# A change to a kernel

A Trainium2 kernel in raw Bass. Each change is traced through the code before it is run; then its result is given, and at the end why.

## The inputs

The reference program's inputs, by name, type and shape:

~~~text
x: float32 [8, 512, 256]
cond_256: float32 [8, 64]
cond_64: float32 [8, 64]
mask_SxS_bk1: bool [512, 512]
L0_cond_Wq: float32 [256, 256]
L0_cond_Wk: float32 [256, 256]
L0_cond_Wv: float32 [256, 256]
L0_cond_Wo: float32 [256, 256]
L0_cond_rms_scale: float32 [256]
L0_cond_Wc: float32 [512, 64]
L0_cond_bc: float32 [512]
L1_cond_rms_w: float32 [256]
L1_cond_wg_W: float32 [256, 8]
L1_cond_wg_b: float32 [8]
L1_cond_gg_W: float32 [64, 8]
L1_cond_gg_b: float32 [8]
L1_cond_W1: float32 [8, 256, 512]
L1_cond_b1: float32 [8, 512]
L1_cond_W2: float32 [8, 512, 512]
L1_cond_b2: float32 [8, 512]
L1_cond_W3: float32 [8, 512, 256]
L1_cond_b3: float32 [8, 256]
L2_cond_input_basis: float32 [64, 256]
L2_cond_mode_to_rank: float32 [64, 64]
L2_cond_output_basis: float32 [64, 256]
L3_cond_q_right: float32 [4, 64]
L3_cond_spectral_gate: float32 [1, 1, 1, 64]
~~~

## The kernel

This version passes the check below. Parts that the changes do not touch are left out, as marked.

~~~python
import numpy as np
from contextlib import ExitStack
import concourse.bass as bass
import concourse.mybir as mybir
F32 = mybir.dt.float32
F32R = mybir.dt.float32r
BF16 = mybir.dt.bfloat16
U8 = mybir.dt.uint8
I32 = mybir.dt.int32
U32 = mybir.dt.uint32
ALU = mybir.AluOpType
ACT = mybir.ActivationFunctionType
AX = mybir.AxisListType
P = 128
B, S, E = 8, 512, 256
H = 16
D = E // H
C = 64
NX = 8
M = 512
KT = E // P
ST = S // P
NT = B * ST
GH = 4
NG = H // GH
PARTS = 3
PAIRS = [(0, 0), (1, 0), (0, 1), (1, 1), (0, 2), (2, 0)]
KQ = len(PAIRS) * D
MASKED = -3.0e38
FLOOR = -1.0e38
TW = 256
TT = TW // P
TOPK = 2
NTILES = B * S * TOPK // TW + NX - 1
REGION = B * S + TW
NULL_ROW = NX * REGION
LOST_ROW = NULL_ROW + TW
RW = E + 2
KB = 64
BETA = 3
class Engine:
    def __init__(self, sem):
        self.sem, self.count, self.steps, self.passed = sem, 0, [], {}
    def wait(self, *tokens):
        for sem, value in tokens:
            if value > self.passed.get(sem.name, 0):
                self.passed[sem.name] = value
                self.steps.append((None, sem, value))
    def do(self, op, *args, after=(), mark=True, **kw):
        self.wait(*after)
        self.steps.append((op, args, kw, self.sem if mark else None, 1))
        self.count += mark
        return (self.sem, self.count)
    def now(self):
        return (self.sem, self.count)
    def emit(self, engine):
        for step in self.steps:
            if step[0] is None:
                engine.wait_ge(step[1], step[2])
            else:
                op, args, kw, sem, n = step
# ... lines 62 to 64 left out
class Lane:
    def __init__(self, sem):
        self.sem, self.count = sem, 0
    def start(self, queue, op, out, in_, after=()):
        queue.wait(*after)
        queue.steps.append((op, (out, in_), {}, self.sem, 16))
        self.count += 16
        return (self.sem, self.count)
class Ring:
    def __init__(self, bufs):
        self.bufs, self.free, self.n = bufs, [()] * len(bufs), 0
    def take(self):
        i = self.n % len(self.bufs)
        self.n += 1
        return i, self.bufs[i], self.free[i]
    def give(self, i, *tokens):
        self.free[i] = tokens
# ... lines 82 to 84 left out
def _build(nc, ctx, d, out):
    outer, phase = ctx, [ExitStack()]
    def sb(name, shape, dt=F32):
        return phase[0].enter_context(nc.sbuf_tensor(name, shape, dt))
    def sem(name):
        return ctx.enter_context(nc.semaphore(name))
    def lane(name):
        return Lane(sem("dma_" + name))
    pe, act, dve, pool, sp = (Engine(sem("progress_" + n)) for n in ("pe", "act", "dve", "pool", "sp"))
    V, A, G, T = nc.vector, nc.scalar, nc.gpsimd, nc.tensor
    load = nc.sync.dma_start
    bank = [ctx.enter_context(nc.psum_tensor(f"bank{i}", [P, 512], F32)) for i in range(8)]
    def lasting(name, shape, dt=F32):
        return outer.enter_context(nc.sbuf_tensor(name, shape, dt))
    ident = lasting("ident", [P, P])
    empty = lasting("empty", [P, TT, RW])
    table = lasting("table", [P, 2 * NTILES + NX], I32)
    mtrT = lasting("mtrT", [KB, KB])
    obm = lasting("obm", [KB, E])
    basis = lasting("basis", [KB, E])
    quat = lasting("quat", [P, KT, E])
    cond_cols = lasting("cond_cols", [C, 2, B])
    below = lasting("below", [KB, KB])
# ... lines 108 to 113 stand in the diff
    xw = [sb(f"xw{i}", [P, ST, RW]) for i in range(TOPK)]
    x1T = sb("x1T", [P, KT, S])
    wg = sb("wg", [P, KT, NX])
    rmsw = sb("rmsw", [P, KT])
    ggw = sb("ggw", [C + 2, NX])
    condR = sb("condR", [C + 2, B])
    newton = sb("newton", [P, 4, ST])
    ints = sb("ints", [P, 2 * NX + NT + 1 + NTILES], I32)
    flts = sb("flts", [P, 2 * NX + NT + 1 + NTILES])
# ... lines 123 to 126 left out
    ranks = sb("ranks", [P, 2 * ST, NX])
    run = [sb(f"run{i}", [P, ST + 1, NX]) for i in range(2)]
    idx = [sb(f"idx{i}", [P, TOPK, ST], U32) for i in range(2)]
    tb = sb("tb", [P, 10, NX])
    tbi = sb("tbi", [P, NX], I32)
    x1T_flat = x1T[:, :, :].rearrange("p k s -> p (k s)")
    tj = x1T_flat[:, 0:2 * NTILES * NX].rearrange("p (a t x) -> p a t x", a=2, x=NX)
    tv = x1T_flat[:, 2 * NTILES * NX:(2 * NX + 6) * NTILES].rearrange("p (a t) -> p a t", a=6)
    wqk = sb("wqk", [P, 2, KT, E])
# ... lines 136 to 154 stand in the diff
    osb = sb("osb", [P, ST, E])
    mask8 = osb[:, :, :].rearrange("p s e -> p (s e)").bitcast(U8).rearrange("p (a s t) -> p a s t", a=2, s=ST)
    ssq = sb("ssq", [P, 4, ST])
    condS = sb("condS", [C + 1, B])
    condw = sb("condw", [C, 3, B])
    wc = sb("wc", [C + 1, 2 * E])
    rmsb = sb("rmsb", [P, E])
    gain = [sb(f"gain{i}", [P, E]) for i in range(2)]
    shift = [sb(f"shift{i}", [P, E]) for i in range(2)]
    x_dram, xT_dram = d["x"], d["xT"]
    split_dram = nc.dram_tensor("split_parts", (B, 2, PARTS, H // 8 * P, S), BF16, kind="Internal").ap()
# ... lines 166 to 173 stand in the diff
    last_x_use = {}
    def load_x(b):
        free = last_x_use.get(b - 2, ())
        t_xT[b] = l_x[b % 2].start(sp, load, xT[b % 2][:, :, :],
                                   xT_dram[:, b * S:(b + 1) * S].rearrange("(k p) s -> p k s", p=P), after=free)
    last_xin_use = {}
    def load_xin(b):
        t_xin[b] = l_xin[b % 2].start(sp, load, xin[b % 2][:, :, :],
# ... lines 182 to 254 stand in the diff
    junks = Ring(junk)
    rests = Ring(rest)
    l_parts = [lane(f"parts{i}") for i in range(2)]
    l_stack = [lane(f"stack{i}") for i in range(2)]
    l_mrow = [lane(f"mrow{i}") for i in range(2)]
    parts_free = [(), ()]
    t_parts, t_stack, t_v = {}, {}, {}
    stack_free = {}
    v_free = {}
    def project(b, qk, half):
        i, ps, free = misc.take()
        for k in range(KT):
            t = pe.do(T.matmul, ps[:, :], wqk[:, qk, k, half * P:(half + 1) * P], xT[b % 2][:, k, :],
                      start=(k == 0), stop=(k == KT - 1), mark=(k == KT - 1), after=[t_w, t_xT[b], *free])
# ... lines 269 to 277 left out
        t_out = l_parts[qk].start(sp, load, split_dram[b, qk][:, half * P:(half + 1) * P, :].rearrange("n p s -> p n s"),
# ... lines 279 to 282 left out
    def stack(b):
        for qk in range(2):
            dst = (qst, kst)[qk][b % 2]
            for r, pair in enumerate(PAIRS):
                t_stack[b, qk] = l_stack[qk].start(
                    sp, load, dst[r * D:(r + 1) * D, :, :],
                    split_dram[b, qk, pair[qk]].rearrange("(h d) s -> d h s", d=D),
                    after=[t_parts[b, qk], *(stack_free[b - 2] if b >= 2 else ())])
    def project_v(b, st):
# ... lines 292 to 298 stand in the diff
        if st == ST - 1:
            last_x_use[b] = (t,)
            if b + 2 < B:
                load_x(b + 2)
    t_gain, gain_free = {}, {}
    def modulation(b):
        i, ps, free = misc.take()
        t = pe.do(T.matmul, ps[:, :], condS[:, b:b + 1].to_broadcast([C + 1, P]), wc[:, :], start=True, stop=True,
                  after=[t_cs, t_cond1, t_c, *free])
        t_s = act.do(A.activation, shift[b % 2][:, :], ps[:, 0:E], ACT.Copy, after=[t, *gain_free.get(b - 2, ())])
        t_g = dve.do(V.scalar_tensor_tensor, gain[b % 2][:, :], ps[:, E:2 * E], 1.0, rmsb[:, :], ALU.add, ALU.mult,
                     after=[t_s, *gain_free.get(b - 2, ())])
        misc.give(i, t_s, t_g)
        t_gain[b] = (t_s, t_g)
    t_max, max_free, t_m3, m3_free, mrow_free, t_mrow = {}, {}, {}, {}, {}, {}
    def row_maxima(gi, hh, st):
        b, h = gi // NG, gi % NG * GH + hh
        i, ps, free = row_scores.take()
        t = pe.do(T.matmul, ps[:, :], qst[b % 2][0:KQ, h, st * P:(st + 1) * P], kst[b % 2][0:KQ, h, :],
# ... lines 318 to 324 stand in the diff
        n, dst = negm[gi % 2], m3[gi % 2]
        v = [dst[:, :, :, k].rearrange("p s h -> p h s") for k in range(PARTS)]
        t = pool.do(G.tensor_scalar, n[:, 0], rowmax[gi % 2][:, :, :], -1.0, None, ALU.mult, after=[t_max[gi]])
        max_free[gi] = (t,)
        t = pool.do(G.tensor_copy, v[0], n[:, 0], after=[t, *m3_free.get(gi - 2, ())])
        t = pool.do(G.tensor_tensor, n[:, 1], n[:, 0], v[0], ALU.subtract, after=[t])
        t = pool.do(G.tensor_copy, v[1], n[:, 1], after=[t])
        t_m3[gi] = pool.do(G.tensor_tensor, v[2], n[:, 1], v[1], ALU.subtract, after=[t])
    def maxima_rows(gi):
        i, ps, free = misc.take()
        for st in range(ST):
            t = pe.do(T.matmul, ps[0:GH * PARTS, st * P:(st + 1) * P],
                      m3[gi % 2][:, st].rearrange("p h n -> p (h n)"), identb[:, :], start=True, stop=True,
                      mark=(st == ST - 1), after=[t_m3[gi], t_idb, *free])
        m3_free[gi] = (t,)
        t = act.do(A.activation, mrow[gi % 2][:, :], ps[0:GH * PARTS, :], ACT.Copy,
                   after=[t, *mrow_free.get(gi - 2, ())])
        misc.give(i, t)
        b = gi // NG
        for hh in range(GH):
            h = gi % NG * GH + hh
            t_mrow[gi] = l_mrow[gi % 2].start(sp, load, qst[b % 2][KQ:KQ + PARTS, h, :],
                                              mrow[gi % 2][hh * PARTS:(hh + 1) * PARTS, :],
                                              after=[t, *stack_free.get(b - 2, ())])
        mrow_free[gi] = (t_mrow[gi],)
    t_prob = {}
# ... lines 351 to 365 stand in the diff
        b = gi // NG
        js = []
        for hh in range(GH):
            h = gi % NG * GH + hh
            j, pr, tp = t_prob.pop((gi, kt, hh))
            js.append(j)
            t = pe.do(T.matmul, av_bank[32 * hh:32 * hh + 32, :], vaug[b % 2][:, kt, h, :], pr[:, :],
                      start=(kt == 0), stop=(kt == ST - 1), mark=(hh == GH - 1),
                      after=[tp, t_v[b], t_zero[b % 2], *(av_free[0] if kt == 0 else ())])
        for j in js:
            probs.give(j, t)
        t_av[gi] = t
        if gi % NG == NG - 1 and kt == ST - 1:
            v_free[b] = (t,)
    t_oT, turned_free, oT_free = {}, [(), ()], {}
    def normalise(gi):
# ... lines 382 to 388 left out
        if u:
            t_oT[gi // 2] = dve.do(V.transpose, oT[b % 2][:, gi % NG // 2, :],
                                   turned[0][:, :, :].rearrange("p a c -> p (a c)"),
                                   after=[t_n, *oT_free.get(b - 2, ())])
            turned_free[0], turned_free[1] = (t_oT[gi // 2],), (t_n,)
    osb_free = [()]
    t_osb = {}
    def output_projection(b, st):
        i, ps, free = misc.take()
        for g in range(NG // 2):
            t = pe.do(T.matmul, ps[:, 0:E], oT[b % 2][:, g, st * P:(st + 1) * P], wo[:, g, :], start=(g == 0),
                      stop=(g == NG // 2 - 1), mark=(g == NG // 2 - 1), after=[t_oT[b * NG // 2 + g], t_wo, *free])
        if st == ST - 1:
            oT_free[b] = (t,)
        t_osb[b] = act.do(A.activation, osb[:, st, :], ps[:, 0:E], ACT.Copy, after=[t, *osb_free[0]])
        misc.give(i, t_osb[b])
    t_x1 = {}
    l_x1 = lane("x1")
# ... lines 407 to 417 stand in the diff
            t = q.do(O.tensor_tensor, tmp, y, y, ALU.mult, after=[t])
            t = q.do(O.tensor_tensor, tmp, tmp, v, ALU.mult, after=[t])
# ... lines 420 to 429 stand in the diff
            j, jk, jfree = junks.take()
# ... lines 431 to 449 stand in the diff
            load_xin(b + 2)
    spare = [misc]
    t_elim = [None]
    def gram():
        i, ps, free = spare[0].take()
        t = pe.do(T.matmul, ps[0:KB, 0:KB], raw[:, 0], raw[:, 0], start=True, stop=True, after=[t_small, *free])
        t = dve.do(V.scalar_tensor_tensor, elim[:, 0:KB], ident[0:KB, 0:KB], 1e-4, ps[0:KB, 0:KB], ALU.mult,
                   ALU.add, after=[t, t_id])
        spare[0].give(i, t)
        t_elim[0] = dve.do(V.tensor_copy, elim[:, KB:2 * KB], raw[:, 1], after=[t])
    def eliminate(j):
        i, ps, free = spare[0].take()
        t = pe.do(T.matmul, ps[0:KB, 0:2 * KB], ident[0:KB, j:j + 1].to_broadcast([KB, KB]), elim[:, :],
                  start=True, stop=True, after=[t_elim[0], t_id, *free])
# ... lines 464 to 470 left out
    def orthogonalise():
# ... lines 472 to 476 left out
        v(V.tensor_scalar, mtrT[:, :], elim[:, KB:2 * KB], pivot[:, 4:5], None, ALU.mult)
        v(V.tensor_tensor_reduce, below[:, :], mtrT[:, :], raw[:, 1], 1.0, 0.0, ALU.mult, ALU.add, pivot[:, 5:6])
        v(V.tensor_scalar, pivot[:, 6:7], pivot[:, 5:6], 0.0, 2.0, ALU.is_ge, ALU.mult)
        v(V.tensor_scalar, pivot[:, 7:8], pivot[:, 6:7], -1.0, None, ALU.add)
        t_mtr[:] = [v(V.tensor_scalar, mtrT[:, :], mtrT[:, :], pivot[:, 7:8], None, ALU.mult)]
    def last_matrices():
        gram()
        yield
        for j in range(KB - 1):
            eliminate(j)
            yield
        orthogonalise()
        yield
        yield from quaternions()
# ... lines 491 to 497 stand in the diff
            yield
            i, ps, free = misc.take()
            for st in range(ST):
                t = pe.do(T.transpose, ps[:, st * P:(st + 1) * P], xw[0][:, st, k * P:(k + 1) * P], ident[:, :],
                          mark=(st == ST - 1), after=[t_xw[b, 0], t_id, *free])
            t = act.do(A.activation, x1T[:, k, :], ps[:, :], ACT.Copy, after=[t, *x1T_free[0]])
            misc.give(i, t)
        for st in range(ST):
            j, jk, jfree = junks.take()
            t_s = dve.do(V.tensor_tensor_reduce, jk[:, 0:E], xw[0][:, st, 0:E], xw[0][:, st, 0:E], 1.0, 0.0,
                         ALU.mult, ALU.add, newton[:, 0, st:st + 1], after=[t_xw[b, 0], *jfree])
# ... lines 509 to 515 stand in the diff
    def wide(a):
        return a.unsqueeze(2).to_broadcast([P, ST, NX])
    oh, eq = (gt[:, 4], gt[:, 5]), gt[:, 3]
    t_cnt = {}
    def choose(b):
        i, ps, free = misc.take()
        for st in range(ST):
            for k in range(KT):
                pe.do(T.matmul, ps[:, st * NX:(st + 1) * NX], x1T[:, k, st * P:(st + 1) * P], wg[:, k],
                      start=(k == 0), stop=(k == KT - 1), mark=False, after=[t_gate[b][0], t_wg, *free])
        t = pe.do(T.matmul, ps[:, ST * NX:(ST + 1) * NX], condR[:, b:b + 1].to_broadcast([C + 2, P]), ggw[:, :],
                  start=True, stop=True, after=[t_small, t_const])
        x1T_free[0] = (t,)
        yield
# ... lines 530 to 561 left out
    def place(b):
        i, ps, free = misc.take()
# ... lines 564 to 567 left out
        cnt_free[0] = (t,)
# ... lines 569 to 572 left out
        now, before = run[b % 2], run[(b + 1) % 2]
        small(G.tensor_copy, now[:, 0], before[:, ST], after=[t])
        for st in range(ST):
            small(G.tensor_tensor, now[:, st + 1], now[:, st], ranks[:, ST + st], ALU.add)
        slot = gt[:, 6]
        t_rank_free[:] = [small(G.tensor_tensor, slot, now[:, 0:ST], ranks[:, 0:ST], ALU.add)]
        small(G.tensor_tensor, slot, slot, first_row.unsqueeze(1).to_broadcast([P, ST, NX]), ALU.add)
        for k in range(TOPK):
            t = small(G.tensor_tensor, eq, oh[k], slot, ALU.mult)
            yield
            yield
            t = dve.do(V.tensor_reduce, gs[:, 6], eq, AX.X, ALU.add, after=[t])
            small(G.tensor_scalar, gs[:, 7], gs[:, 4 + k], 0.0, flts[:, n_lost:n_lost + 1], ALU.is_equal, ALU.mult,
                  after=[t])
            small(G.tensor_tensor, gs[:, 7], gs[:, 7], gs[:, 6], ALU.add)
            t = small(G.tensor_copy, idx[b % 2][:, k], gs[:, 7], after=idx_free.get(b - 2, ()))
        t_run[0] = t
        for k in range(TOPK):
# ... lines 591 to 596 stand in the diff
    t_lg_free, t_rank_free = [], []
    idx_free, t_sc = {}, [None, None]
    l_sc = [lane(f"scatter{k}") for k in range(TOPK)]
    def scatter_rows(index, src):
        return G.indirect_dma_start(routed, bass.IndirectOffsetOnAxis(ap=index, axis=0), src, None)
    def start_scatter(lane_, queue, index, src, after=()):
        queue.wait(*after)
        queue.steps.append((scatter_rows, (index, src), {}, lane_.sem, 16))
        lane_.count += 16
        return (lane_.sem, lane_.count)
    def project_steps(b):
        return [lambda qk=qk, half=half: project(b, qk, half) for qk in range(2) for half in range(2)]
    def value_steps(b):
        return [lambda: stack(b)] + [lambda st=st: project_v(b, st) for st in range(ST)]
    def finish_steps(b):
        return ([lambda: modulation(b)] + [lambda st=st: output_projection(b, st) for st in range(ST)]
                + [lambda: chains.append(chain(b))])
    chains = []
# ... lines 615 to 639 stand in the diff
                if 0 <= i - 2 < n_groups:
                    exponentials(i - 2, k, n)
                if n == 1 and 0 <= g < n_groups:
# ... lines 643 to 649 stand in the diff
            for _ in range(2 if len(todo) > 12 else 1):
                if todo:
                    todo.pop(0)()
    while todo:
# ... lines 654 to 661 stand in the diff
    v(V.tensor_scalar, tbi[:, :], counts, float(TW - 1), None, ALU.add, after=[t_run[0]])
    v(V.tensor_scalar, tbi[:, :], tbi[:, :], TW.bit_length() - 1, None, ALU.arith_shift_right)
    v(V.tensor_copy, tb[:, 0], tbi[:, :])
    v(V.tensor_copy, tb[:, 1], tb[:, 0])
    for n, step in enumerate((1, 2, 4)):
        v(V.tensor_copy, tb[:, 2 + n, 0:step], tb[:, 1 + n, 0:step])
        v(V.tensor_tensor, tb[:, 2 + n, step:], tb[:, 1 + n, step:], tb[:, 1 + n, :NX - step], ALU.add)
    end, base = tb[:, 4], tb[:, 5]
    v(V.tensor_tensor, base, end, tb[:, 0], ALU.subtract)
    tile_no = flts[:, n_tile:n_tile + NTILES]
    def over_tiles(a):
        return a.unsqueeze(1).to_broadcast([P, NTILES, NX])
    def over_experts(a):
        return a.unsqueeze(2).to_broadcast([P, NTILES, NX])
    expert, left8, first, chunk, used = (tv[:, n] for n in range(5))
# ... lines 677 to 683 left out
    v(V.tensor_scalar, used, expert, float(NX), float(TW), ALU.is_lt, ALU.mult)
    v(V.tensor_tensor, chunk, chunk, used, ALU.mult)
    v(V.scalar_tensor_tensor, table[:, 0:NTILES], expert, float(REGION), chunk, ALU.mult, ALU.add)
    v(V.tensor_scalar, table[:, NTILES:2 * NTILES], expert, float(NX - 1), None, ALU.min)
    t_table = v(V.tensor_tensor, table[:, 2 * NTILES:], first_row, counts, ALU.add)
    l_pad = lane("pad")
    regs = {}
    def read_table(key, column, top):
        def op():
            regs[key] = nc.sync.value_load(table[0:1, column:column + 1], min_val=0, max_val=top)
        sp.steps.append((op, (), {}, None, 0))
    def dynamic(lane_, out, in_, after=()):
        sp.wait(*after)
# ... lines 697 to 703 stand in the diff
                lambda: empty[:, :, :])
    l_pad.start(sp, load, routed[NULL_ROW:NULL_ROW + TW, :].rearrange("(t p) c -> p t c", p=P), empty[:, :, :])
    t_pad = l_pad.start(sp, load, x2_dram[B * S:, :].rearrange("(t p) c -> p t c", p=P), empty[:, :, 0:E])
    attention_done = [pe.now(), act.now(), dve.now(), pool.now(), t_x1[B - 1], *t_sc, t_pad]
    for q in (pe, act, dve, pool, sp):
# ... lines 709 to 720 stand in the diff
    bias3 = [sb(f"bias3_{i}", [P, E]) for i in range(NS)]
    rows = [sb(f"rows{i}", [P, TT, RW]) for i in range(NS)]
    full = [sb(f"full{i}", [P, TW]) for i in range(4)]
    fullT = sb("fullT", [P, KT * TW])
    rowsT = [[sb(f"rowsT{i}_{n}", [P, KT, TW], F32R) for n in range(2)] for i in range(2)]
    hid1 = [[sb(f"hid1_{i}_{n}", [P, HT, TW], F32R) for n in range(2)] for i in range(2)]
    hid2 = [[sb(f"hid2_{i}_{n}", [P, HT, TW], F32R) for n in range(2)] for i in range(2)]
    yout = [sb(f"yout{i}", [P, TT, E]) for i in range(2)]
    ab = [sb(f"ab{i}", [P, KT, E]) for i in range(B)]
# ... lines 730 to 743 stand in the diff
        if j >= NTILES:
            return
        n = j % NS
        read_table("row", j, NULL_ROW)
        t_rows[j] = dynamic(l_row[n], lambda: rows[n][:, :, :],
                            lambda: routed[bass.ds(regs["row"], TW), :].rearrange("(t p) c -> p t c", p=P),
                            after=rows_free.get(j - NS, ()))
        read_table("expert", NTILES + j, NX - 1)
        dynamic(l_bias[n], lambda: bias[n][:, :],
                lambda: d["b12"][bass.ds(regs["expert"], 1)].rearrange("e p c -> p (e c)"),
# ... lines 754 to 768 stand in the diff
        a = W_COLS[layer][0] + c * CW
        src = raw_w[layer][j % NR][:, c * CW:(c + 1) * CW]
        hi, lo = w_hi[j % 2][:, a:a + CW], w_lo[j % 2][:, a:a + CW]
        t = act.do(A.activation, hi, src, ACT.Copy, after=[t_raw[layer, j], *split_free.get((layer, j - 2), ())])
        t = dve.do(V.tensor_tensor, lo, src, hi.bitcast(F32), ALU.subtract,
                   after=[t, *split_free.get((layer, j - 2), ())])
        t_split.setdefault((layer, j), []).append(t)
        raw_free[layer, j] = tuple(t_split[layer, j])
        if (c + 1) * CW == W_COLS[layer][1] - W_COLS[layer][0]:
            fetch_weights(layer, j + NR)
    def products(ps, weights, factors, last, after):
        for k, (w, x) in enumerate(zip(weights, factors)):
            for n, (p, q) in enumerate(((0, 0), (0, 1), (1, 0))):
# ... lines 782 to 784 left out
    def turn(j):
        i, ps, free = turns.take()
        for k in range(KT):
            for tt in range(TT):
                t = pe.do(T.transpose, ps[:, k * TW + tt * P:k * TW + (tt + 1) * P],
                          rows[j % NS][:, tt, k * P:(k + 1) * P], ident[:, :],
                          mark=(k == KT - 1 and tt == TT - 1), after=[t_rows[j], *free])
# ... lines 792 to 809 left out
        i, ps, free = hidden.take()
# ... lines 811 to 819 left out
        i, ps, free = hidden.take()
# ... lines 821 to 832 left out
        return G.indirect_dma_start(x2_dram, bass.IndirectOffsetOnAxis(ap=index, axis=0), src, None,
                                    compute_op=ALU.add)
    def layer3(j, tt):
        o = W_COLS[2][0]
        i, ps, free = outs.take()
# ... lines 838 to 844 left out
        t_w = act.do(A.activation, y, y, ACT.Copy, scale=rows[j % NS][:, tt, E:E + 1], after=[t_b])
# ... lines 846 to 864 left out
    QD = E // 4
    t_q = [None]
    def quaternions_load():
        for dst, src, n in ((scratch[0], "cond", B * C), (scratch[1][:, 0:E], "q_right", E)):
            l_q.start(sp, load, dst, d[src].rearrange("b c -> (b c)").unsqueeze(0).to_broadcast([P, n]))
        t_q[0] = l_q.start(sp, load, scratch[1][:, E:E + QD], d["gate"].unsqueeze(0).to_broadcast([P, QD]))
    def quaternions():
# ... lines 872 to 874 left out
        inv, tmp = scratch[1][:, E + 2 * QD:E + 3 * QD], scratch[1][:, E + 3 * QD:2 * E]
# ... lines 876 to 927 left out
    def combined(b):
# ... lines 929 to 931 left out
        yield
        i, ps, free = turns.take()
        t = pe.do(T.matmul, ps[0:KB, 0:E], mtrT[:, :], r[:, 0], start=True, stop=True, after=[t, *t_mtr, *free])
        t = act.do(A.activation, r[:, 1], ps[0:KB, 0:E], ACT.Copy, scale=cond_cols[:, 0, b:b + 1],
                   after=[t, *rc_free.get(b - 2, ())])
        turns.give(i, t)
        yield
        i, ps, free = turns.take()
        for k in range(KT):
            t = pe.do(T.matmul, ps[:, k * E:(k + 1) * E], basis[:, k * P:(k + 1) * P], r[:, 1], start=True, stop=True,
                      after=[t, *free])
        rc_free[b] = (t,)
        t_ab[b] = dve.do(V.tensor_tensor, ab[b][:, :, :].rearrange("p k e -> p (k e)"), ps[:, :],
                         quat[:, :, :].rearrange("p k e -> p (k e)"), ALU.add, after=[t, *t_quat])
# ... lines 946 to 953 stand in the diff
    for j in range(2, NS):
        fetch_rows(j)
    spare[0] = turns
    quaternions_load()
    turn(0)
    split_weights(0, 0, 0)
    split_weights(0, 0, 1)
    for m in range(HT):
# ... lines 962 to 1001 left out
    for b in range(B):
        t_T = []
        for k in range(KT):
            i, ps, free = turns.take()
            for st in range(ST):
                t = pe.do(T.transpose, ps[:, st * P:(st + 1) * P], x2b[b % NL][:, st, k * P:(k + 1) * P], ident[:, :],
                          mark=(st == ST - 1), after=[t_x2[b], *free])
# ... lines 1009 to 1011 left out
        for st in range(ST):
# ... lines 1013 to 1026 left out
    sp.wait(t_out[B - 2], t_out[B - 1])
# ... lines 1028 to 1062 left out
~~~

## The check

Each version is built for the chip and then run in the instruction-level simulator with its race detector on. The run must end, and the outputs must be finite and agree with the reference within bounds. A version can fail by a data race, a semaphore race, a deadlock, NaN or inf, wrong values, a read of memory that it has not written, or a refusal by the build. The simulator fills memory that was never written with NaN and refuses most reads of bytes that still belong to an earlier tile.

## Change 1, to the kernel above

~~~diff
--- before.py
+++ after.py
@@ -108,6 +108,7 @@
     elim = lasting("elim", [KB, 2 * KB])
     raw = lasting("raw", [KB, 2, KB])
     pivot = lasting("pivot", [KB, 8])
+    stacks0 = [lasting(f"{n}0", [P, H, S], BF16) for n in ("qst", "kst")]
     identb = sb("identb", [P, P], BF16)
     upper = sb("upper", [P, P], BF16)
     ones = sb("ones", [P, P], BF16)
@@ -136,19 +137,21 @@
     wv = sb("wv", [P, KT, E])
     wo = sb("wo", [P, NG // 2, E])
     mneg = sb("mneg", [P, 2, ST, S], BF16)
+    most = sb("most", [P, ST, S], BF16)
+    LIMITED = {(0, 1): (dve, V)}
     xT = [sb(f"xT{i}", [P, KT, S]) for i in range(2)]
     xin = [sb(f"xin{i}", [P, ST, E]) for i in range(2)]
     parts = [sb(f"parts{i}", [P, 2, PARTS, S], BF16) for i in range(2)]
     rest = [sb(f"rest{i}", [P, S]) for i in range(2)]
-    qst = [sb(f"qst{i}", [P, H, S], BF16) for i in range(2)]
-    kst = [sb(f"kst{i}", [P, H, S], BF16) for i in range(2)]
+    qst = [stacks0[0], sb("qst1", [P, H, S], BF16)]
+    kst = [stacks0[1], sb("kst1", [P, H, S], BF16)]
     vaug = [sb(f"vaug{i}", [P, ST, H, 32]) for i in range(2)]
     junk = [sb(f"junk{i}", [P, S], BF16) for i in range(2)]
     rowmax = [sb(f"rowmax{i}", [P, GH, ST]) for i in range(2)]
     negm = [sb(f"negm{i}", [P, 2, GH, ST]) for i in range(2)]
     m3 = [sb(f"m3_{i}", [P, ST, GH, PARTS], BF16) for i in range(2)]
     mrow = [sb(f"mrow{i}", [GH * PARTS, S], BF16) for i in range(2)]
-    pt = [sb(f"pt{i}", [P, S]) for i in range(8)]
+    pt = [sb(f"pt{i}", [P, S]) for i in range(11)]
     turned = [sb(f"turned{i}", [P, 16, 32]) for i in range(2)]
     rden = [sb(f"rden{i}", [P, 16]) for i in range(2)]
     oT = [sb(f"oT{i}", [P, NG // 2, S]) for i in range(2)]
@@ -166,8 +169,7 @@
     l_w = lane("weights")
     t_w = None
     for i, n in enumerate(("WqT", "WkT")):
-        l_w.start(sp, load, wqk[:, i], d[n].rearrange("(k p) e -> p k e", p=P))
-    t_w = l_w.start(sp, load, wv[:, :, :], d["WvT"].rearrange("(k p) e -> p k e", p=P))
+        t_w = l_w.start(sp, load, wqk[:, i], d[n].rearrange("(k p) e -> p k e", p=P))
     l_x = [lane(f"xT{i}") for i in range(2)]
     l_xin = [lane(f"xin{i}") for i in range(2)]
     t_xT, t_xin = {}, {}
@@ -182,73 +184,16 @@
                                       x_dram[b * S:(b + 1) * S, :].rearrange("(j p) e -> p j e", p=P),
                                       after=last_xin_use.get(b - 2, ()))
     load_x(0)
+    t_wv = lane("value_weights").start(sp, load, wv[:, :, :], d["WvT"].rearrange("(k p) e -> p k e", p=P))
     l_m = lane("masks")
     l_m.start(sp, load, mask8[:, 0], d["mask"].rearrange("(j p) t -> p j t", p=P))
     t_mask = l_m.start(sp, load, mask8[:, 1], d["maskT"].rearrange("(j p) t -> p j t", p=P))
-    l_c = lane("conditioning")
-    l_c.start(sp, load, condw[:, 0], d["condT"])
-    l_c.start(sp, load, wc[0:C], d["WcT"])
-    l_c.start(sp, load, wc[C:C + 1], d["bc"].unsqueeze(0))
-    t_c = l_c.start(sp, load, rmsb[:, :], d["rms_scale"].unsqueeze(0).to_broadcast([P, E]))
+    load_x(1)
     t_id0 = pool.do(G.memset, ident[:, :], 0.0)
     t_id = pool.do(G.affine_select, out=ident[:, :], in_=ident[:, :], compare_op=ALU.not_equal, fill=1.0,
                    base=0, pattern=[[-1, P]], channel_multiplier=1, after=[t_id0])
-    t_zero = []
-    for i in range(2):
-        t = pool.do(G.memset, vaug[i][:, :, :, D:32], 0.0, after=[pool.now()])
-        t_zero.append(pool.do(G.memset, vaug[i][:, :, :, D:D + 1], 1.0, after=[t]))
-        pool.do(G.memset, kst[i][KQ:KQ + PARTS, :, :], 1.0, after=[pool.now()])
-    t_kones = pool.now()
-    t_cond1 = pool.do(G.memset, condS[C:C + 1, :], 1.0, after=[pool.now()])
-    l_wo = lane("wo")
-    for g in range(GH):
-        for u in range(2):
-            t_wo = l_wo.start(sp, load, wo[32 * g + D * u:32 * g + D * u + D],
-                              d["WoT"].rearrange("(G u g d) e -> g u d G e", u=2, g=GH, d=D)[g, u])
-    load_x(1)
-    load_xin(0)
-    l_s = lane("small")
-    for dst, src in ((wg[:, :, :], d["wg_W"].rearrange("(k p) x -> p k x", p=P)),
-                     (rmsw[:, :], d["rms_w"]),
-                     (ggw[0:C], d["gg_W"]), (ggw[C:C + 1], d["gg_b"].unsqueeze(0)),
-                     (ggw[C + 1:C + 2], d["wg_b"].unsqueeze(0)), (condR[0:C], d["condT"]),
-                     (cond_cols[:, 0], d["condT"]), (cond_cols[:, 1], d["cond64T"]),
-                     (raw[:, 0], d["mtr"]), (raw[:, 1], d["mtrT"]), (basis[:, :], d["input_basis"]),
-                     (obm[:, :], d["output_basis"])):
-        t_small = l_s.start(sp, load, dst, src)
-    def constant(op, *args, **kw):
-        return pool.do(op, *args, after=[pool.now()], **kw)
-    n_rev, n_base, n_tok, n_lost, n_tile = 0, NX, 2 * NX, 2 * NX + NT, 2 * NX + NT + 1
-    constant(G.iota, ints[:, n_rev:n_rev + NX], [[-1, NX]], base=NX, channel_multiplier=0)
-    constant(G.iota, ints[:, n_base:n_base + NX], [[REGION, NX]], base=0, channel_multiplier=0)
-    constant(G.iota, ints[:, n_tok:n_tok + NT], [[P, NT]], base=0, channel_multiplier=1)
-    constant(G.iota, ints[:, n_lost:n_lost + 1], [[1, 1]], base=LOST_ROW, channel_multiplier=1)
-    constant(G.iota, ints[:, n_tile:n_tile + NTILES], [[1, NTILES]], base=0, channel_multiplier=0)
-    constant(G.iota, empty[:, :, E + 1].bitcast(I32), [[P, TT]], base=B * S, channel_multiplier=1)
-    constant(G.memset, empty[:, :, 0:E + 1], 0.0)
-    constant(G.memset, condR[C:C + 2, :], 1.0)
-    constant(G.memset, ones[:, :], 1.0)
-    constant(G.memset, run[1][:, ST, :], 0.0)
-    constant(G.affine_select, out=upper[:, :], in_=ones[:, :], compare_op=ALU.is_gt, fill=0.0, base=0,
-             pattern=[[1, P]], channel_multiplier=-1)
-    constant(G.memset, below[:, :], -1.0)
-    t_const = constant(G.affine_select, out=below[:, :], in_=below[:, :], compare_op=ALU.is_gt, fill=0.0,
-                       base=0, pattern=[[-1, KB]], channel_multiplier=1)
-    t_flt = dve.do(V.tensor_copy, flts[:, :], ints[:, :], after=[t_const])
-    rev, first_row = flts[:, n_rev:n_rev + NX], flts[:, n_base:n_base + NX]
-    t_wg = None
-    for k in range(KT):
-        t_wg = dve.do(V.tensor_scalar, wg[:, k], wg[:, k], rmsw[:, k:k + 1], None, ALU.mult, after=[t_small])
-    t_idb = dve.do(V.tensor_copy, identb[:, :], ident[:, :], after=[t_id])
-    t_mn = dve.do(V.tensor_scalar, mneg[:, 0], mask8[:, 0], MASKED, None, ALU.mult, after=[t_mask])
-    t_mn = dve.do(V.tensor_scalar, mneg[:, 1], mask8[:, 1], MASKED, None, ALU.mult)
-    t_e = act.do(A.activation, condw[:, 1], condw[:, 0], ACT.Exp, scale=-1.0, after=[t_c])
-    t = dve.do(V.tensor_scalar, condw[:, 2], condw[:, 1], 1.0, None, ALU.add, after=[t_e])
-    t = dve.do(V.reciprocal, condw[:, 1], condw[:, 2], after=[t])
-    t = dve.do(V.tensor_tensor, condS[0:C], condw[:, 0], condw[:, 1], ALU.mult, after=[t])
-    t_cs = t
-    row_scores = Ring(bank[0:2])
-    col_scores = Ring(bank[2:5])
+    row_scores = Ring(bank[0:3])
+    col_scores = Ring(bank[3:5])
     misc = Ring(bank[6:8])
     av_bank, av_free = bank[5], [()]
     probs = Ring(pt)
@@ -292,7 +237,7 @@
         i, ps, free = misc.take()
         for k in range(KT):
             t = pe.do(T.matmul, ps[:, 0:E], xT[b % 2][:, k, st * P:(st + 1) * P], wv[:, k, :],
-                      start=(k == 0), stop=(k == KT - 1), mark=(k == KT - 1), after=[t_w, t_xT[b], *free])
+                      start=(k == 0), stop=(k == KT - 1), mark=(k == KT - 1), after=[t_wv, t_xT[b], *free])
         t_v[b] = act.do(A.activation, vaug[b % 2][:, st, :, 0:D], ps[:, 0:E].rearrange("p (h d) -> p h d", d=D),
                         ACT.Copy, after=[t, *v_free.get(b - 2, ())])
         misc.give(i, t_v[b])
@@ -318,7 +263,7 @@
                   start=True, stop=True, after=[t_stack[b, 0], t_stack[b, 1], *free])
         j, jk, jfree = junks.take()
         t_max[gi] = dve.do(V.tensor_tensor_reduce, jk[:, :], ps[:, :], mneg[:, 0, st, :], 1.0, FLOOR, ALU.add,
-                           ALU.max, rowmax[gi % 2][:, hh, st:st + 1], after=[t, *jfree, *max_free.get(gi - 2, ())])
+                           ALU.max, rowmax[gi % 2][:, hh, st:st + 1], after=[t, t_mn, *jfree, *max_free.get(gi - 2, ())])
         junks.give(j, t_max[gi])
         row_scores.give(i, t_max[gi])
     def split_maxima(gi):
@@ -351,15 +296,20 @@
     def exponentials(gi, kt, hh):
         b, h = gi // NG, gi % NG * GH + hh
         i, ps, free = col_scores.take()
+        limit = LIMITED.get((kt % 2, hh))
         t = pe.do(T.matmul, ps[:, :], kst[b % 2][0:KQ + PARTS, h, kt * P:(kt + 1) * P],
-                  qst[b % 2][0:KQ + PARTS, h, :], start=True, stop=False, mark=False,
+                  qst[b % 2][0:KQ + PARTS, h, :], start=True, stop=bool(limit), mark=bool(limit),
                   after=[t_mrow[gi], t_kones, *free])
-        t = pe.do(T.matmul, ps[:, :], identb[:, :], mneg[:, 1, kt, :], start=False, stop=True, after=[t_mn])
+        if not limit:
+            t = pe.do(T.matmul, ps[:, :], identb[:, :], mneg[:, 1, kt, :], start=False, stop=True, after=[t_mn])
         if gi % NG == NG - 1 and kt == ST - 1 and hh == GH - 1:
             stack_free[b] = (t,)
         j, pr, pfree = probs.take()
         t = act.do(A.activation, pr[:, :], ps[:, :], ACT.Exp, scale=float(D) ** -0.5, after=[t, *pfree])
         col_scores.give(i, t)
+        if limit:
+            q, O = limit
+            t = q.do(O.tensor_tensor, pr[:, :], pr[:, :], most[:, kt, :], ALU.min, after=[t, t_mn])
         t_prob[gi, kt, hh] = (j, pr, t)
     t_av = {}
     def weighted_values(gi, kt):
@@ -407,11 +357,12 @@
     t_xw, xw_free = {}, [(), ()]
     x2_dram = nc.dram_tensor("x2", (B * S + TW, E), F32, kind="Internal").ap()
     routed = nc.dram_tensor("routed", (LOST_ROW + P, RW), F32, kind="Internal").ap()
-    def inverse_rms(sums, after):
-        t = pool.do(G.tensor_scalar, sums[:, 1], sums[:, 0], 1.0 / E, 1e-6, ALU.mult, ALU.add, after=[after])
-        return inverse_root(sums[:, 3], sums[:, 1], sums[:, 2], t)
-    def inverse_root(y, v, tmp, t, on=None):
-        q, O = on or (pool, G)
+    def inverse_rms(sums, after, on):
+        q, O = on
+        t = q.do(O.tensor_scalar, sums[:, 1], sums[:, 0], 1.0 / E, 1e-6, ALU.mult, ALU.add, after=[after])
+        return inverse_root(sums[:, 3], sums[:, 1], sums[:, 2], t, on)
+    def inverse_root(y, v, tmp, t, on):
+        q, O = on
         t = q.do(O.tensor_scalar, y.bitcast(I32), v.bitcast(I32), -0.5, float(0x5f3759df), ALU.mult, ALU.add,
                  after=[t])
         for _ in range(BETA):
@@ -420,10 +371,13 @@
             t = q.do(O.tensor_scalar, tmp, tmp, -0.5, 1.5, ALU.mult, ALU.add, after=[t])
             t = q.do(O.tensor_tensor, y, y, tmp, ALU.mult, after=[t])
         return t
+    def helper(b):
+        return (pool, G) if b < B - 1 else (dve, V)
     def residual(b):
+        q, O = helper(b)
         if b == 0:
             load_xin(1)
-        t_s = pool.do(G.tensor_tensor, xin[b % 2][:, :, :], xin[b % 2][:, :, :],
+        t_s = q.do(O.tensor_tensor, xin[b % 2][:, :, :], xin[b % 2][:, :, :],
                       shift[b % 2][:, :].unsqueeze(1).to_broadcast([P, ST, E]), ALU.add,
                       after=[t_xin[b], *t_gain[b]])
         for st in range(ST):
@@ -431,19 +385,19 @@
             t = dve.do(V.tensor_tensor_reduce, jk[:, 0:E], osb[:, st, :], osb[:, st, :], 1.0, 0.0, ALU.mult,
                        ALU.add, ssq[:, 0, st:st + 1], after=[t_osb[b], *jfree])
             junks.give(j, t)
-        t = inverse_rms(ssq, t)
-        for _ in range(6):
+        t = inverse_rms(ssq, t, helper(b))
+        for _ in range(6 if b < B - 1 else 0):
             yield
         for st in range(ST):
             t_g = dve.do(V.scalar_tensor_tensor, osb[:, st, :], osb[:, st, :], ssq[:, 3, st:st + 1],
                          gain[b % 2][:, :], ALU.mult, ALU.mult, after=[t, *t_gain[b]])
         for k in range(TOPK):
-            t = pool.do(G.tensor_tensor, xw[k][:, :, 0:E], xin[b % 2][:, :, :], osb[:, :, :], ALU.add,
+            q, O = (pool, G) if k else helper(b)
+            t = q.do(O.tensor_tensor, xw[k][:, :, 0:E], xin[b % 2][:, :, :], osb[:, :, :], ALU.add,
                         after=[t_g, t_s, *xw_free[k]])
             t_xw[b, k] = t
-        osb_free[0] = (t,)
+        osb_free[0] = last_xin_use[b] = (t, t_xw[b, 0])
         gain_free[b] = (t_g, t_s)
-        last_xin_use[b] = (t,)
         t_x1[b] = l_x1.start(sp, load, x2_dram[b * S:(b + 1) * S, :].rearrange("(j p) e -> p j e", p=P),
                              xw[0][:, :, 0:E], after=[t_xw[b, 0]])
         if b + 2 < B:
@@ -491,7 +445,7 @@
         for b in range(B):
             yield from combined(b)
             yield
-    x1T_free, t_gate, t_run, cnt_free = [()], {}, [t_const], [()]
+    x1T_free, t_gate, t_run, cnt_free = [()], {}, [()], [()]
     gate_ps = {}
     def gate_logits(b):
         for k in range(KT):
@@ -509,7 +463,7 @@
             junks.give(j, t_s)
             if st % 2:
                 yield
-        t_s = inverse_rms(newton, t_s)
+        t_s = inverse_rms(newton, t_s, helper(b))
         t_gate[b] = (t, t_s)
     def small(op, *args, after=(), **kw):
         return pool.do(op, *args, after=[pool.now(), *after], **kw)
@@ -591,6 +545,8 @@
             for st in range(ST):
                 t_sc[k] = start_scatter(l_sc[k], pool, idx[b % 2][:, k, st:st + 1], xw[k][:, st, :],
                                         after=[t, t_xw[b, k]])
+                if b < B - 1 and st % 2:
+                    yield
         xw_free[0] = (t_sc[0], t_x1[b])
         xw_free[1] = (t_sc[1],)
         idx_free[b] = tuple(t_sc)
@@ -615,25 +571,89 @@
     def chain(b):
         for part, pause in ((residual, 8), (gate_logits, 4), (choose, 4), (place, 0)):
             yield from part(b)
-            for _ in range(pause):
-                yield
+            if b < B - 1:
+                for _ in range(pause):
+                    yield
     for step in project_steps(0) + value_steps(0):
         step()
+    l_c = lane("conditioning")
+    l_c.start(sp, load, condw[:, 0], d["condT"])
+    l_c.start(sp, load, wc[0:C], d["WcT"])
+    l_c.start(sp, load, wc[C:C + 1], d["bc"].unsqueeze(0))
+    t_c = l_c.start(sp, load, rmsb[:, :], d["rms_scale"].unsqueeze(0).to_broadcast([P, E]))
+    t_zero = []
+    for i in range(2):
+        t = pool.do(G.memset, vaug[i][:, :, :, D:32], 0.0, after=[pool.now()])
+        t_zero.append(pool.do(G.memset, vaug[i][:, :, :, D:D + 1], 1.0, after=[t]))
+        pool.do(G.memset, kst[i][KQ:KQ + PARTS, :, :], 1.0, after=[pool.now()])
+    t_kones = pool.now()
+    t_cond1 = pool.do(G.memset, condS[C:C + 1, :], 1.0, after=[pool.now()])
+    l_wo = lane("wo")
+    for g in range(GH):
+        for u in range(2):
+            t_wo = l_wo.start(sp, load, wo[32 * g + D * u:32 * g + D * u + D],
+                              d["WoT"].rearrange("(G u g d) e -> g u d G e", u=2, g=GH, d=D)[g, u])
+    load_xin(0)
+    l_s = lane("small")
+    for dst, src in ((wg[:, :, :], d["wg_W"].rearrange("(k p) x -> p k x", p=P)),
+                     (rmsw[:, :], d["rms_w"]),
+                     (ggw[0:C], d["gg_W"]), (ggw[C:C + 1], d["gg_b"].unsqueeze(0)),
+                     (ggw[C + 1:C + 2], d["wg_b"].unsqueeze(0)), (condR[0:C], d["condT"]),
+                     (cond_cols[:, 0], d["condT"]), (cond_cols[:, 1], d["cond64T"]),
+                     (raw[:, 0], d["mtr"]), (raw[:, 1], d["mtrT"]), (basis[:, :], d["input_basis"]),
+                     (obm[:, :], d["output_basis"])):
+        t_small = l_s.start(sp, load, dst, src)
+    def constant(op, *args, **kw):
+        return pool.do(op, *args, after=[pool.now()], **kw)
+    n_rev, n_base, n_tok, n_lost, n_tile = 0, NX, 2 * NX, 2 * NX + NT, 2 * NX + NT + 1
+    constant(G.iota, ints[:, n_rev:n_rev + NX], [[-1, NX]], base=NX, channel_multiplier=0)
+    constant(G.iota, ints[:, n_base:n_base + NX], [[REGION, NX]], base=0, channel_multiplier=0)
+    constant(G.iota, ints[:, n_tok:n_tok + NT], [[P, NT]], base=0, channel_multiplier=1)
+    constant(G.iota, ints[:, n_lost:n_lost + 1], [[1, 1]], base=LOST_ROW, channel_multiplier=1)
+    constant(G.iota, ints[:, n_tile:n_tile + NTILES], [[1, NTILES]], base=0, channel_multiplier=0)
+    constant(G.iota, empty[:, :, E + 1].bitcast(I32), [[P, TT]], base=B * S, channel_multiplier=1)
+    constant(G.memset, empty[:, :, 0:E + 1], 0.0)
+    constant(G.memset, condR[C:C + 2, :], 1.0)
+    constant(G.memset, ones[:, :], 1.0)
+    constant(G.memset, run[1][:, ST, :], 0.0)
+    constant(G.affine_select, out=upper[:, :], in_=ones[:, :], compare_op=ALU.is_gt, fill=0.0, base=0,
+             pattern=[[1, P]], channel_multiplier=-1)
+    constant(G.memset, below[:, :], -1.0)
+    t_const = constant(G.affine_select, out=below[:, :], in_=below[:, :], compare_op=ALU.is_gt, fill=0.0,
+                       base=0, pattern=[[-1, KB]], channel_multiplier=1)
+    rev, first_row = flts[:, n_rev:n_rev + NX], flts[:, n_base:n_base + NX]
+    t_idb = dve.do(V.tensor_copy, identb[:, :], ident[:, :], after=[t_id])
+    t_mn = dve.do(V.tensor_scalar, mneg[:, 0], mask8[:, 0], MASKED, None, ALU.mult, after=[t_mask])
+    dve.do(V.tensor_scalar, mneg[:, 1], mask8[:, 1], MASKED, None, ALU.mult)
+    t_mn = dve.do(V.tensor_scalar, most[:, :, :], mask8[:, 1], MASKED, -MASKED, ALU.mult, ALU.add)
+    t_flt = t_wg = t_cs = None
+    def prepare():
+        nonlocal t_flt, t_wg, t_cs
+        t_flt = dve.do(V.tensor_copy, flts[:, :], ints[:, :], after=[t_const])
+        for k in range(KT):
+            t_wg = dve.do(V.tensor_scalar, wg[:, k], wg[:, k], rmsw[:, k:k + 1], None, ALU.mult, after=[t_small])
+        t_e = act.do(A.activation, condw[:, 1], condw[:, 0], ACT.Exp, scale=-1.0, after=[t_c])
+        t = dve.do(V.tensor_scalar, condw[:, 2], condw[:, 1], 1.0, None, ALU.add, after=[t_e])
+        t = dve.do(V.reciprocal, condw[:, 1], condw[:, 2], after=[t])
+        t = dve.do(V.tensor_tensor, condS[0:C], condw[:, 0], condw[:, 1], ALU.mult, after=[t])
+        t_cs = t
     n_groups = B * NG
     todo = []
-    for i in range(n_groups + 3):
+    for i in range(n_groups + 4):
         b = i // NG
-        if i % NG == 0 and b + 1 < B:
+        if (i == 2 or i % NG == 0 and i) and b + 1 < B:
             todo += project_steps(b + 1)
+        if i == 1:
+            todo.append(prepare)
         if i % NG == 2:
             if b + 1 < B:
                 todo += value_steps(b + 1)
-            if 0 <= b - 1 < B:
-                todo += finish_steps(b - 1)
+        if i % NG == 3 and 0 <= b - 1 < B:
+            todo += finish_steps(b - 1)
         for k in range(ST):
             if k == 0 and 0 <= i - 1 < n_groups:
                 split_maxima(i - 1)
-            g, kt = (i - 2, k - 1) if k else (i - 3, ST - 1)
+            g, kt = (i - 2, k - 2) if k > 1 else (i - 3, ST - 2 + k)
             for n in range(GH):
                 if i < n_groups:
                     row_maxima(i, k, n)
@@ -643,7 +663,7 @@
                     weighted_values(g, kt)
                 if chains and next(chains[0], chains) is chains:
                     chains.pop(0)
-            if k == 0 and 0 <= i - 3 < n_groups:
+            if k == 1 and 0 <= i - 3 < n_groups:
                 normalise(i - 3)
             if k == 2 and 0 <= i - 1 < n_groups:
                 maxima_rows(i - 1)
@@ -654,8 +674,9 @@
         todo.pop(0)()
     side = last_matrices()
     for rest_of_batch in chains:
-        for _ in rest_of_batch:
-            next(side)
+        for n, _ in enumerate(rest_of_batch):
+            if n % 2:
+                next(side)
     def v(op, *args, after=(), **kw):
         return dve.do(op, *args, after=[dve.now(), *after], **kw)
     counts = run[(B - 1) % 2][:, ST, :]
@@ -697,7 +718,27 @@
         sp.steps.append((lambda: load(out(), in_()), (), {}, lane_.sem, 16))
         lane_.count += 16
         return (lane_.sem, lane_.count)
+    HT = M // P
+    CW = 512
+    NR, NS = 2, 5
+    W_COLS = ((0, KT * M), (KT * M, (KT + HT) * M), ((KT + HT) * M, (KT + HT) * M + HT * E))
+    W_SRC = ((d["W1"], M), (d["W2"], M), (d["W3"], E))
+    stacks = [a[:, :, :].rearrange("p h s -> p (h s)").bitcast(F32) for a in stacks0]
+    raw_w = [[stacks[i][:, a:b] for i in range(NR)] for a, b in W_COLS]
+    l_w3 = [[lane(f"w{n}_{i}") for i in range(NR)] for n in range(3)]
+    t_raw, raw_free = {}, {(layer, j - NR): stack_free[B - 2] for layer in range(3) for j in range(NR)}
+    def fetch_weights(layer, j):
+        if j >= NTILES:
+            return
+        src, width = W_SRC[layer]
+        read_table("expert", NTILES + j, NX - 1)
+        t_raw[layer, j] = dynamic(
+            l_w3[layer][j % NR], lambda: raw_w[layer][j % NR][:, :].rearrange("p (k m) -> p k m", m=width),
+            lambda: src[bass.ds(regs["expert"], 1)].rearrange("e (k p) m -> p (e k) m", p=P),
+            after=raw_free.get((layer, j - NR), ()))
     sp.wait(t_table)
+    for layer in range(3):
+        fetch_weights(layer, 0)
     for x in range(NX):
         read_table("pad", 2 * NTILES + x, NULL_ROW - TW)
         dynamic(l_pad, lambda: routed[bass.ds(regs["pad"], TW), :].rearrange("(t p) c -> p t c", p=P),
@@ -709,12 +750,6 @@
         q.wait(*attention_done)
     phase[0].close()
     phase[0] = ExitStack()
-    HT = M // P
-    CW = 512
-    NR, NS = 2, 5
-    W_COLS = ((0, KT * M), (KT * M, (KT + HT) * M), ((KT + HT) * M, (KT + HT) * M + HT * E))
-    W_SRC = ((d["W1"], M), (d["W2"], M), (d["W3"], E))
-    raw_w = [[sb(f"raw_w{n}_{i}", [P, b - a]) for i in range(NR)] for n, (a, b) in enumerate(W_COLS)]
     w_hi = [sb(f"w_hi{i}", [P, W_COLS[2][1]], F32R) for i in range(2)]
     w_lo = [sb(f"w_lo{i}", [P, W_COLS[2][1]], F32R) for i in range(2)]
     bias = [sb(f"bias{i}", [P, 2 * HT]) for i in range(NS)]
@@ -730,14 +765,13 @@
     rcob = [sb(f"rcob{i}", [KB, 2, E]) for i in range(2)]
     NL = 4
     x2b = [sb(f"x2b{i}", [P, ST, E]) for i in range(NL)]
-    l_w3 = [[lane(f"w{n}_{i}") for i in range(NR)] for n in range(3)]
     l_row = [lane(f"rows{i}") for i in range(NS)]
     l_bias = [lane(f"bias{i}") for i in range(NS)]
     hidden = Ring(bank[0:4])
     outs = Ring(bank[4:6])
     turns = Ring(bank[6:8])
     fulls = Ring(full)
-    t_raw, raw_free, t_split, split_free = {}, {}, {}, {}
+    t_split, split_free = {}, {}
     t_rows, rows_free, t_bias, bias_free = {}, {}, {}, {}
     t_y, t_rT, rT_free, t_h1, h1_free, t_h2, h2_free, y_free = {}, {}, {}, {}, {}, {}, {}, {}
     def fetch_rows(j):
@@ -754,15 +788,6 @@
                 after=bias_free.get(j - NS, ()))
         t_bias[j] = dynamic(l_bias[n], lambda: bias3[n][:, :],
                             lambda: d["b3"][bass.ds(regs["expert"], 1)].to_broadcast([P, E]))
-    def fetch_weights(layer, j):
-        if j >= NTILES:
-            return
-        src, width = W_SRC[layer]
-        read_table("expert", NTILES + j, NX - 1)
-        t_raw[layer, j] = dynamic(
-            l_w3[layer][j % NR], lambda: raw_w[layer][j % NR][:, :].rearrange("p (k m) -> p k m", m=width),
-            lambda: src[bass.ds(regs["expert"], 1)].rearrange("e (k p) m -> p (e k) m", p=P),
-            after=raw_free.get((layer, j - NR), ()))
     def split_weights(layer, j, c):
         if j >= NTILES:
             return
@@ -946,8 +971,6 @@
         turns.give(i, t_ab[b])
     t_ab, rc_free = {}, {}
     fetch_rows(0)
-    for layer in range(3):
-        fetch_weights(layer, 0)
     fetch_rows(1)
     for layer in range(3):
         fetch_weights(layer, 1)
~~~

### Trace

1. The diff, in order.
- `stacks0`: qst0 and kst0 become lasting. `most` is added, and pt goes from 8 to 11.
- `t_w` covers wqk only; `t_wv` gets its own lane. Conditioning, memset, small and constant setup moves after batch 0's projections; part of it goes into `prepare`.
- Rings: row scores use banks 0-2, column scores banks 3-4.
- `project_v` waits on `t_wv`; `row_maxima` waits on `t_mn`.
- `exponentials`: for `(kt % 2, hh) == (0, 1)`, one matmul and a DVE `min` with `most`.
- `helper(b)`: batch 7 uses DVE for norms and residual; osb/xin free tokens change.
- `t_run` starts as `[()]`; `place` gains yields; `chain` loses pauses for batch 7.
- Schedule: 36 trips, weighted values two k behind, `normalise` at k == 1, finish steps at i%4 == 3; side steps halved.
- Raw weights alias `stacks0`, and their first fetch comes before the attention barrier.

2. Does phase one fit? Growth is 4096 for `most` plus 3*2048 = 10240 bytes. Lasting tensors without stacks: 512+2064+344+256+1024+1024+2048+64+256+512+512+32 = 8648. Printed phase tensors:
- identb, upper, ones 768; xw 8256; x1T 4096; wg to newton 200; ints and flts 704; ranks to tbi 992: 15016.
- wqk 4096, wv 2048, wo 2048, mneg 8192, most 4096, xT 8192, xin 8192, parts 12288, rest 4096: 53248.
- the four stacks 65536, vaug 16384, junk 2048, rowmax/negm/m3 576, mrow 2048, pt 22528, turned 4096, rden 128, oT 8192: 121536.
- osb 4096, ssq/condS/condw 192, wc 2048, rmsb 1024, gain and shift 4096: 11456.

The sum is 201256 + 8648 = 209904. The Trainium skill gives about 208 KiB usable, leaving about 3,000 bytes. Lines 123 to 126 are left out; the visible `gt` index up to 6 ([P, ST, NX] planes of 128 bytes) and `gs` up to 7 (16 bytes each) point to about 1 KiB, plus small count tiles. It appears to fit, with some risk.

3. Phase two: lasting grows by 2*16384 = 32768. The removed raw_w had 1024+2048+1024 = 4096 floats, twice, also 32768. Neutral. Each stack holds 16*512*2 = 16384 bytes, exactly 4096 floats.

4. Can the early weight fetch overwrite live stacks? `raw_free` holds `stack_free[B - 2]`, batch 6, the last even batch. It is set at kt 3, hh 3; key (1, 3) is not in LIMITED, so the token is the marked second matmul, after all reads by PE. Those matmuls waited on `t_stack`, `t_mrow` and `t_kones`, so earlier writers are ordered as well. `sp.wait(t_table)` precedes `read_table`. Slot 1 is fetched after the barrier, and the (layer, -1) key exists. Ordered.

5. Is any moved name used before it exists? `project(0)` and `project_v(0)` use `t_w`, `t_wv`, `t_xT`, all defined. vaug columns D:32 and kst rows 96-98 are disjoint from what batch 0 writes; consumers wait on `t_zero` and `t_kones`. `load_x(2)` makes sp wait for batch 0's value matmuls, which need none of the later loads. `prepare` runs in trip 1; the first modulation runs in trip 7. `t_id` stays ahead of its readers.

6. `t_run = [()]`: a `()` inside an `after` list would fail to unpack. The printed read is `after=[t_run[0]]` after all batches, when it holds a token. Lines 564-572 are partly left out, and the printed `now`/`before` copy takes `after=[t]`. No printed early read.

7. Probability ring. At n == 1 of k, live entries are four from k-2, four from k-1, two from k: ten of eleven. The four are then given back before (k, 2). A slot is therefore never taken before `give`. Last group 31: exponentials at i=33, weighted kt 2 and 3 at i=34 k 0 and 1, `normalise(31)` right after. The next group's kt 0 starts at k=2, after `av_free` can be set.

8. Does the later `v_free` miss `project_v`? `v_free[0]` is set at i=6, k=1, n=1. At i=6, todo holds only the five value steps: k=0 pops `stack(2)`, k=1 pops `project_v(2, 0)` after the n loop. The token is present. `stack_free[0]` came at i=5, k=3. For batch 1, projects run in trip 2, stack and three values in trip 3, the fourth at i=4; group 4 maxima begin at i=4. Finish for batch 7 is added at i=35, the last trip.

9. The `min`. `mask8*MASKED - MASKED` is exactly 0 where masked and 3e38 elsewhere, which bf16 holds finite. pr and `most` both start at partition 0. `t_mn` is the last of three DVE tokens, so it covers both mneg halves. Could exp give inf before the clamp? With an unmasked score in the row, the masked excess needs scale*(s - max) above 88, a difference over 350. A fully masked row would have max -1e38 and inf; the check's masks are not printed. The column bank is returned with the ACT token, before `t` is reassigned. PE waits on the DVE token.

10. Helper on DVE for batch 7. Pool's batch 6 work on `newton` must end before DVE writes it: `t_xw[7, 0]` waits `xw_free[0]` with `t_sc[0]`, and that scatter was issued after pool waited for the end of `place(6)`. For `ssq`, DVE already waited on pool's batch 6 result. Each DVE step of the root waits on its predecessor, which matters as the Trainium skill says same-engine read-after-write is not safe without it. `osb_free` and `last_xin_use` carry both engines' tokens. The pool reader of `newton` in `choose` is left out; `t_gate[b]` carries the DVE token for it.

11. New yields in `place` split scatters only between enqueues; `xw_free` is set after all. Fewer side steps defer work to the second phase; the loop there is left out.

12. Forecast: the riskiest new access is the early fetch into `stacks0`, closed by `stack_free[B - 2]`. The remaining doubts are the space margin and the left-out lines. No printed line yields a failure, so a pass is expected.

Verdict before the run: it passes the check (chance of passing: 80 in 100).

### Result

The version passed the check.

## Why change 1 passed

A near version failed with a data race:

~~~text
RaceCondition: Single-core race (core 0)
READ(mneg) without proper synchronization with prior op WRITE(mneg) which is DVE instruction #6, but this READ is only synchronized with DVE instructions through #4.
Prior Instruction I-7054 : DVE TensorScalarPtr wait:S[dma_masks]>=32 out=[dt.bfloat16@mneg_set:[[4096, 128], [1, 2048]]] in=[dt.uint8@osb_set:[[4096, 128], [1, 2048]], -300000000000000000000000000000000000000] op0=AluOpType.mult reverse0=False op1=AluOpType.bypass reverse1=False apply_transpose=False is_tensor_scalar_addr=False is_scalar_tensor_tensor=False is_tensor_tensor_scan=False negate_second_output=False  update:S[progress_dve]++1
[cut]
~~~

From that version to this one:

~~~diff
--- before.py
+++ after.py
@@ -264,5 +264,5 @@
         j, jk, jfree = junks.take()
         t_max[gi] = dve.do(V.tensor_tensor_reduce, jk[:, :], ps[:, :], mneg[:, 0, st, :], 1.0, FLOOR, ALU.add,
-                           ALU.max, rowmax[gi % 2][:, hh, st:st + 1], after=[t, *jfree, *max_free.get(gi - 2, ())])
+                           ALU.max, rowmax[gi % 2][:, hh, st:st + 1], after=[t, t_mn, *jfree, *max_free.get(gi - 2, ())])
         junks.give(j, t_max[gi])
         row_scores.give(i, t_max[gi])
~~~

The easiest break was the first read of `mneg`. In the earlier kernel the DVE ops that write it were queued before `project_steps(0)`. The first `row_maxima` matmul waits on `t_stack`, and so, likely through a left-out copy in `project`, on a later DVE count that covered the masks. The change queues the mask writes after batch 0's projections, so that chain now ends below them.

The near version shows this. DVE #6 writes `mneg` from `mask8` after `S[dma_masks]>=32`: the `mneg[:, 0]` op. The read is synchronized only through #4. The message is cut before naming the reader; likely it is the first `tensor_tensor_reduce` in `row_maxima`, since the one differing line adds `t_mn` to its `after`. In this version `t_mn` is the token of the `most` write, queued after both `mneg` writes, so its count covers them.

The deciding rule comes from the message: a DVE read needs a wait that reaches the earlier DVE write, or an explicit drain between them. The Trainium skill's VectorE page agrees that the DRAIN after every DVE op does not make a same-engine read-after-write safe, but says one intervening DVE op removed the stale read it measured. Two printed DVE ops stand between here, so harm on a chip in the near version is unclear (not run).

The trace in hindsight. The forecast was right. The decision rested on step 4 (`stack_free[B - 2]`) and the lack of a printed failure.

Step 9 has the deciding fact, "it covers both mneg halves", but uses it for the `min`. Step 1 lists the wait in `row_maxima` without judging it, and step 5 checks moved names without asking which DVE wait the `mneg` reader lost. The last step calls the early fetch riskiest; the near version's run points to `mneg`.

Recounted: 209904 bytes, about 3,000 left, 32768 for the raw weights and ten of eleven slots all hold. The result settles the space doubt of step 2 and, for the simulator, the left-out lines behind steps 6, 10 and 11.

To carry over. When setup writes move behind other work on the same engine, recompute the engine count that each reader's waits reach and check that it covers those writes, a reader on the writing engine included.
